# A change to a kernel

A Trainium2 kernel in Tile for eight cores. Each change is traced through the code before it is run; then its result is given, and at the end why.

## The inputs

From the reference program:

~~~python
kernel_name = 'mk_conv_attn_hybrid_d2_conv_nchw256_r2_5ba38e'
~~~

The reference program's inputs, by name, type and shape, before any split over the cores:

~~~text
x: bfloat16 [2, 128, 32, 32]
L0_conv_wq: bfloat16 [128, 128]
L0_conv_bq: bfloat16 [128]
L0_conv_wk: bfloat16 [128, 128]
L0_conv_bk: bfloat16 [128]
L0_conv_wv: bfloat16 [128, 128]
L0_conv_bv: bfloat16 [128]
L0_conv_gamma: bfloat16 [128]
L0_conv_beta: bfloat16 [128]
L1_attn_Wqkv: bfloat16 [128, 3072]
L1_attn_bqkv: bfloat16 [3072]
L1_attn_W0: bfloat16 [1024, 128]
L1_attn_b0: bfloat16 [128]
L1_ffn_Wr: bfloat16 [128, 8]
L1_ffn_br: bfloat16 [8]
L1_ffn_W1: bfloat16 [8, 128, 256]
L1_ffn_b1: bfloat16 [8, 256]
L1_ffn_W2: bfloat16 [8, 256, 128]
L1_ffn_b2: bfloat16 [8, 128]
L1_ffn_gamma: bfloat16 [128]
L1_ffn_beta: bfloat16 [128]
~~~

## The kernel

This version passes the check below.

~~~python
from contextlib import ExitStack
import numpy as np
import ml_dtypes
import concourse.bass as bass
from concourse import mybir
F32 = mybir.dt.float32
BF = mybir.dt.bfloat16
F16 = mybir.dt.float16
AX = mybir.AxisListType
ALU = mybir.AluOpType
ACT = mybir.ActivationFunctionType
GROUPS = [list(range(8))]
SCALE = 128 ** -0.5
NEG = -1.0e30
def input_shard_spec():
    return {"x": ("core_a", None, None, None)}
def conv_mask():
    m = np.arange(1024)[:, None]
    flat = np.arange(49)[None, :] * 1024 + m
    centre, tap = flat // 49, flat % 49
    y = centre // 32 + tap // 7 - 3
    x = centre % 32 + tap % 7 - 3
    ok = (y >= 0) & (y < 32) & (x >= 0) & (x < 32)
    mask = np.full((1024, 1024), NEG, np.float32)
    q = np.broadcast_to(m, flat.shape)
    mask[q[ok], (y * 32 + x)[ok]] = 0.0
    mask = mask.reshape(2, 4, 128, 1024).transpose(1, 2, 0, 3).reshape(4, 128, 2048)
    return mask.astype(ml_dtypes.bfloat16)
def spans(base, third):
    r0 = -(-(base - third) // 3)
    r1 = (base + 1023 - third) // 3
    return r0, r1 - r0 + 1, 3 * r0 + third - base
def pieces(r0, n):
    out, r = [], r0
    while r < r0 + n:
        m = min(r0 + n, (r // 512 + 1) * 512) - r
        out.append((r // 512 % 2, r // 1024 * 512 + r % 512, m, r - r0))
        r += m
    return out
def gather(tc, dst, src):
    gathers(tc, [(dst, src)])
def gathers(tc, pairs):
    with tc.collective(replica_groups=GROUPS, shared_outs=[d for d, _ in pairs], sems=len(pairs)) as cc:
        incs = [
            cc.remote_dma_broadcast_einops(d, s, remote_sem=sem, repeat="R p f -> S p R f")
            for (d, s), sem in zip(pairs, cc.sems)
        ]
        for (d, _), sem, inc in zip(pairs, cc.sems, incs):
            cc.wait_inc(sem, inc, acquire=[d])
def kernel(tc, ins, outs):
    nc = tc.nc
    ET = mybir.EngineType
    pid = nc.partition_id()
    qb = pid % 4
    img = pid // 4
    t_mask = nc.inline_tensor(conv_mask(), name="t_mask")
    tab_np = np.concatenate(
        [
            np.eye(128, dtype=np.float32),
            np.kron(np.eye(32), np.full((4, 4), 0.25)).astype(np.float32),
            np.eye(128).astype(ml_dtypes.bfloat16).view(np.float32),
            np.eye(128, dtype=np.float16).view(np.float32),
        ],
        axis=1,
    )
    t_tab = nc.inline_tensor(tab_np, name="t_tab")
    cls = np.zeros((3, 384), np.float16)
    cls[(1 + np.arange(384)) % 3, np.arange(384)] = 1
    t_cls = nc.inline_tensor(cls, name="t_cls")
    two = np.kron(np.eye(128, 2), np.ones((1, 256))).astype(ml_dtypes.bfloat16)
    t_two = nc.inline_tensor(two, name="t_two")
    with (
        tc.sbuf_pool(name="cst", bufs=1) as cst,
        tc.manual_schedule(engines={ET.PE, ET.DVE, ET.Activation, ET.Pool}),
        ExitStack() as rest,
        ExitStack() as banks,
    ):
        psm = rest.enter_context(tc.psum_pool(name="psm", bufs=2))
        pss = banks.enter_context(tc.psum_pool(name="pss", bufs=3))
        def big(name):
            return pss.tile([128, 1024], F32, name=name, tag="s")
        def bigh(name, dt):
            return pss.tile([128, 2048], dt, name=name, tag="s")
        def small(name, dt=F32):
            return psm.tile([128, 512 if dt is F32 else 1024], dt, name=name, tag="m")
        xt = cst.tile([128, 1024], BF, name="xt")
        xv = ins["x"][0].rearrange("c h w -> c (h w)")
        nc.sync.dma_start(out=xt[:, 0:512], in_=xv[:, 0:512])
        nc.scalar.dma_start(out=xt[:, 512:1024], in_=xv[:, 512:1024])
        wq = cst.tile([128, 128], BF, name="wq")
        wk = cst.tile([128, 128], BF, name="wk")
        wv = cst.tile([128, 128], BF, name="wv")
        nc.scalar.dma_start(out=wq[:], in_=ins["L0_conv_wq"][:, :])
        nc.scalar.dma_start(out=wk[:], in_=ins["L0_conv_wk"][:, :])
        tab = cst.tile([128, 384], F32, name="tab")
        nc.sync.dma_start(out=tab[:], in_=t_tab[:, :])
        id32 = tab[:, 0:128]
        grp_t = tab[:, 128:256]
        idbf = tab[:, 256:320].bitcast(BF)
        id16 = tab[:, 320:384].bitcast(F16)
        nc.scalar.dma_start(out=wv[:], in_=ins["L0_conv_wv"][:, :])
        nc.scalar.preload_act_table_set("natural_log_exp_and_others")
        mask = cst.tile([128, 2, 1024], BF, name="mask")
        nc.sync.dma_start(
            out=mask[:].rearrange("p t k -> p (t k)"),
            in_=t_mask[bass.ds(qb, 1), :, :].rearrange("o p f -> (o p) f"),
        )
        colv = cst.tile([128, 3], BF, name="colv")
        for i, nme in enumerate(("L0_conv_bq", "L0_conv_gamma", "L0_conv_beta")):
            nc.gpsimd.dma_start(out=colv[:, i : i + 1], in_=ins[nme][:].rearrange("(c o) -> c o", o=1))
        wqkv = cst.tile([128, 3, 128, 8], BF, name="wqkv")
        nc.sync.dma_start(out=wqkv[:].rearrange("c t d h -> c (t d h)"), in_=ins["L1_attn_Wqkv"][:, :])
        bqkv = cst.tile([128, 3, 8], BF, name="bqkv")
        nc.sync.dma_start(out=bqkv[:], in_=ins["L1_attn_bqkv"][:].rearrange("(t d h) -> d t h", t=3, h=8))
        w0 = cst.tile([128, 8, 128], BF, name="w0")
        nc.sync.dma_start(out=w0[:], in_=ins["L1_attn_W0"][:, :].rearrange("(d h) o -> d h o", h=8))
        b0b = cst.tile([128, 128], BF, name="b0b")
        nc.sync.dma_start(out=b0b[:], in_=ins["L1_attn_b0"][:].partition_broadcast(128))
        clsm = cst.tile([3, 384], F16, name="clsm")
        nc.sync.dma_start(out=clsm[:], in_=t_cls[:, :])
        w1 = cst.tile([128, 8, 256], BF, name="w1")
        nc.sync.dma_start(out=w1[:], in_=ins["L1_ffn_W1"][:, :, :].rearrange("e d f -> d e f"))
        w2 = cst.tile([128, 8, 2, 2, 128], BF, name="w2")
        nc.sync.dma_start(out=w2[:, :, :, 0, :], in_=ins["L1_ffn_W2"][:, :, :].rearrange("e (k f) d -> f e k d", k=2))
        b1r = cst.tile([128, 8, 128], BF, name="b1r")
        twot = cst.tile([128, 512], BF, name="twot")
        nc.sync.dma_start(out=twot[:], in_=t_two[:, :])
        b2 = cst.tile([1, 8, 128], BF, name="b2")
        nc.sync.dma_start(out=b2[:], in_=ins["L1_ffn_b2"][:, :].rearrange("(o e) d -> o e d", o=1))
        wr = cst.tile([128, 8], BF, name="wr")
        nc.sync.dma_start(out=wr[:], in_=ins["L1_ffn_Wr"][:, :])
        brb = cst.tile([128, 8], BF, name="brb")
        nc.sync.dma_start(out=brb[:], in_=ins["L1_ffn_br"][:].partition_broadcast(128))
        fcol = cst.tile([128, 2], BF, name="fcol")
        nc.sync.dma_start(out=fcol[:, 0:1], in_=ins["L1_ffn_gamma"][:].rearrange("(c o) -> c o", o=1))
        nc.sync.dma_start(out=fcol[:, 1:2], in_=ins["L1_ffn_beta"][:].rearrange("(c o) -> c o", o=1))
        zw = cst.tile([128, 512], BF, name="zw")
        nc.vector.memset(zw[:], 0.0)
        eps5 = cst.tile([128, 1], F32, name="eps5")
        nc.vector.memset(eps5[:], 1e-5)
        ones32 = cst.tile([128, 1], F32, name="ones32")
        nc.vector.memset(ones32[:], 1.0)
        yc0 = cst.tile([128, 2, 256], F16, name="yc0")
        yc = yc0[:, :, 0:128]
        r9 = cst.tile([128, 3, 9], F32, name="r9")
        nc.vector.memset(r9[:], -4.0)
        neg1 = cst.tile([1, 128], BF, name="neg1")
        nc.vector.memset(neg1[:], -1.0)
        ones128 = cst.tile([128, 128], BF, name="ones128")
        nc.vector.memset(ones128[:], 1.0)
        xqb = cst.tile([128, 256], BF, name="xqb")
        for t in range(2):
            nc.gpsimd.tensor_copy(xqb[:, t * 128 : t * 128 + 128], xt[:, bass.ds(qb * 128 + t * 512, 128)])
        ltm = cst.tile([128, 3, 2048], F16, name="ltm")
        ones16 = cst.tile([128, 1], F16, name="ones16")
        nc.vector.memset(ones16[:], 1.0)
        nc.gpsimd.memset(ltm[:].rearrange("c t m -> c (t m)").bitcast(F32), 0.0)
        nc.gpsimd.memset(b1r[:].rearrange("p a b -> p (a b)").bitcast(F32), 0.0)
        nc.gpsimd.memset(yc0[:].rearrange("p a b -> p (a b)").bitcast(F32), 0.0)
        nc.sync.dma_start(out=b1r[0:2, :, :], in_=ins["L1_ffn_b1"][:, :].rearrange("e (k f) -> k e f", k=2))
        wh = cst.tile([128, 3, 128], BF, name="wh")
        nc.gpsimd.tensor_copy(wh[:].unsqueeze(3), wqkv[:, :, :, bass.ds(pid, 1)])
        bh = cst.tile([128, 3], BF, name="bh")
        nc.gpsimd.tensor_copy(bh[:].unsqueeze(2), bqkv[:, :, bass.ds(pid, 1)])
        w0h = cst.tile([128, 128], BF, name="w0h")
        nc.gpsimd.tensor_copy(w0h[:].unsqueeze(1), w0[:, bass.ds(pid, 1), :])
        bh32 = cst.tile([128, 3], F32, name="bh32")
        nc.gpsimd.tensor_copy(bh32[:], bh[:])
        bhs = cst.tile([128, 3], F32, name="bhs")
        nc.gpsimd.tensor_scalar(bhs[:], bh[:], SCALE, None, ALU.mult)
        x1b = cst.tile([128, 2, 128], F32, name="x1b")
        mine = cst.tile([128, 256], F16, name="mine")
        lt = [cst.tile([128, 8, 128], F16, name=f"lt{t}") for t in range(2)]
        ltf = [lt[t][:].rearrange("c r f -> c (r f)") for t in range(2)]
        wv16 = cst.tile([128, 3, 128], F16, name="wv16")
        bw16 = cst.tile([3, 128], F16, name="bw16")
        s_t = [big("s0"), big("s1")]
        def warm(n, dst):
            for _ in range(n):
                nc.tensor.matmul(dst, lhsT=zw[:, 0:128], rhs=zw[:], start=True, stop=True)
        def fill(n, dst):
            for _ in range(n):
                nc.tensor.matmul(dst, lhsT=zw[:, 0:128], rhs=zw[:, 0:128], start=True, stop=True)
        warm(8, s_t[1][:, 0:512])
        gt_ps = small("gt_ps")
        nc.tensor.matmul(gt_ps[:, 0:128], lhsT=wq[:], rhs=wk[:], start=True, stop=True)
        nc.tensor.matmul(gt_ps[:, 128:129], lhsT=wk[:], rhs=colv[:, 0:1], start=True, stop=True)
        st = cst.tile([128, 2, 6], F32, name="st")
        nc.vector.bn_stats(st[:, 0, :], xt[:, 0:512])
        nc.vector.bn_stats(st[:, 1, :], xt[:, 512:1024])
        mv = cst.tile([128, 2], F32, name="mv")
        nc.vector.bn_aggr(mv[:], st[:].rearrange("p a b -> p (a b)"))
        nc.vector.scalar_tensor_tensor(mv[:, 1:2], mv[:, 0:1], mv[:, 0:1], mv[:, 1:2], ALU.mult, ALU.add)
        gs_ps = small("gs_ps")
        nc.tensor.matmul(gs_ps[:, 0:2], lhsT=grp_t, rhs=mv[:], start=True, stop=True)
        gv = cst.tile([128, 3], F32, name="gv")
        nc.vector.scalar_tensor_tensor(
            gv[:, 0:1], gs_ps[:, 0:1], gs_ps[:, 0:1], eps5[:], ALU.mult, ALU.subtract, reverse1=True
        )
        nc.vector.tensor_copy(gv[:, 2:3], gs_ps[:, 0:1])
        rs = cst.tile([128, 1], F32, name="rs")
        nc.scalar.activation(gv[:, 1:2], gs_ps[:, 1:2], ACT.Ln, bias=gv[:, 0:1])
        nc.scalar.activation(rs[:], gv[:, 1:2], ACT.Exp, scale=-0.5)
        def masked(t, hf):
            sl = slice(hf * 512, hf * 512 + 512)
            nc.tensor.matmul(s_t[t][:, sl], lhsT=idbf, rhs=mask[:, t, sl], start=True, stop=False)
        wvt_ps = bigh("wvt_ps", BF)
        nc.tensor.transpose(wvt_ps[:, 0:128], wv[:], idbf)
        wvr = cst.tile([128, 128], F16, name="wvr")
        bg = cst.tile([128, 2], F32, name="bg")
        nc.vector.tensor_copy(bg[:, 0:1], gt_ps[:, 128:129])
        xqn = cst.tile([128, 256], F32, name="xqn")
        nc.vector.tensor_scalar(xqn[:], xqb[:], gv[:, 2:3], None, ALU.subtract)
        gt32 = cst.tile([128, 128], F32, name="gt32")
        nc.scalar.mul(gt32[:], gt_ps[:, 0:128], rs[:])
        nc.scalar.mul(wvr[:], wvt_ps[:, 0:128], rs[:])
        nc.vector.tensor_tensor(bg[:, 1:2], bg[:, 0:1], rs[:], ALU.mult)
        warm(2, s_t[1][:, 0:512])
        masked(0, 0)
        masked(0, 1)
        g_ps = [small(f"g_ps{t}")[:, 0:128] for t in range(2)]
        for t in range(2):
            nc.tensor.matmul(g_ps[t], lhsT=gt32[:], rhs=xqn[:, t * 128 : t * 128 + 128], start=True, stop=True)
        g_hi = cst.tile([128, 2, 128], F16, name="g_hi")
        nc.vector.tensor_scalar(g_hi[:, 0, :], g_ps[0], bg[:, 0:1], rs[:], ALU.add, ALU.mult)
        nc.scalar.activation(g_hi[:, 1, :], g_ps[1], ACT.Identity, bias=bg[:, 1:2], scale=rs[:])
        def logits(g, t):
            for hf in range(2):
                sl = slice(hf * 512, hf * 512 + 512)
                nc.tensor.matmul(s_t[t][:, sl], lhsT=g[:, t, :], rhs=xt[:, sl], start=False, stop=True)
        v16 = cst.tile([128, 8, 128], F16, name="v16")
        v_ps = big("v_ps")
        for kt in range(8):
            nc.tensor.matmul(
                v_ps[:, kt * 128 : kt * 128 + 128], lhsT=xt[:, kt * 128 : kt * 128 + 128], rhs=wvr[:], start=True, stop=True
            )
        nc.scalar.copy(v16[:].rearrange("p a b -> p (a b)"), v_ps[:])
        logits(g_hi, 0)
        masked(1, 0)
        masked(1, 1)
        logits(g_hi, 1)
        p16 = cst.tile([128, 2, 1024], F16, name="p16")
        pt16 = cst.tile([128, 2, 1024], F16, name="pt16")
        sm = cst.tile([128, 2, 4], F32, name="sm")
        dg = cst.tile([128, 2, 128], F16, name="dg")
        pt_ps = [None, None]
        def vmax(t):
            nc.vector.tensor_reduce(sm[:, t, 0:1], s_t[t][:], axis=AX.X, op=ALU.max, negate=True)
        def pexp(t):
            nc.scalar.activation(p16[:, t, :], s_t[t][:], ACT.Exp, bias=sm[:, t, 0:1], accum_out=sm[:, t, 1:2])
        def pdiag(t):
            nc.vector.reciprocal(sm[:, t, 2:3], sm[:, t, 1:2])
            nc.vector.tensor_scalar(dg[:, t, :], id16, sm[:, t, 2:3], None, ALU.mult)
        def ptr(t):
            pt_ps[t] = [big(f"pt_ps{t}{h}") for h in range(2)]
            for kt in range(8):
                nc.tensor.matmul(
                    pt_ps[t][kt // 4][:, kt % 4 * 128 : kt % 4 * 128 + 128],
                    lhsT=p16[:, t, kt * 128 : kt * 128 + 128],
                    rhs=dg[:, t, :],
                    start=True,
                    stop=True,
                )
        def pt_evac(t):
            (nc.scalar.copy if t == 0 else nc.vector.tensor_copy)(pt16[:, t, 0:512], pt_ps[t][0][:, 0:512])
            nc.scalar.copy(pt16[:, t, 512:1024], pt_ps[t][1][:, 0:512])
        def pv(t):
            for kt in range(8):
                nc.tensor.matmul(
                    o_ps[t],
                    lhsT=v16[:, kt, :],
                    rhs=pt16[:, t, kt * 128 : kt * 128 + 128],
                    start=kt == 0,
                    stop=kt == 7,
                )
        vmax(0)
        vmax(1)
        warm(6, big("idle0")[:, 0:512])
        pexp(0)
        pexp(1)
        pdiag(0)
        ptr(0)
        pdiag(1)
        whT_ps = small("whT_ps", BF)
        for t in range(3):
            nc.tensor.transpose(whT_ps[:, t * 128 : t * 128 + 128], wh[:, t, :], idbf)
        whT = cst.tile([128, 3, 128], BF, name="whT")
        pt_evac(0)
        nc.scalar.copy(whT[:].rearrange("p a b -> p (a b)"), whT_ps[:, 0:384])
        ptr(1)
        pt_evac(1)
        o_ps = [small(f"o_ps{t}")[:, 0:128] for t in range(2)]
        pv(0)
        st6 = cst.tile([128, 2, 6], F32, name="st6")
        nc.vector.bn_stats(st6[:, 0, :], o_ps[0])
        pv(1)
        nc.vector.bn_stats(st6[:, 1, :], o_ps[1])
        st96 = cst.tile([128, 8, 12], F32, name="st96")
        gather(tc, st96[:], st6[:].rearrange("p a b -> p (a b)"))
        for e in (0, 4):
            nc.vector.tensor_scalar(w2[:, e : e + 4, :, 1, :], w2[:, e : e + 4, :, 0, :], -1.0, None, ALU.mult)
        gb32 = cst.tile([128, 2], F32, name="gb32")
        nc.vector.tensor_copy(gb32[:], fcol[:])
        br4 = cst.tile([128, 8], F32, name="br4")
        nc.vector.tensor_scalar(br4[:], brb[:], 0.25, None, ALU.mult)
        fc32 = cst.tile([128, 4], F32, name="fc32")
        nc.vector.tensor_copy(fc32[:, 0:2], colv[:, 1:3])
        x1 = cst.tile([128, 2, 128], F32, name="x1")
        xT_ps = [big(f"xT_ps{t}")[:, 0:128] for t in range(2)]
        for t in range(2):
            nc.tensor.matmul(xT_ps[t], lhsT=xqb[:, t * 128 : t * 128 + 128], rhs=idbf, start=True, stop=False)
        idle = big("idle")
        wv_ps = idle[:, 0:512]
        for t in range(3):
            nc.tensor.matmul(wv_ps[:, t * 128 : t * 128 + 128], lhsT=whT[:, t, :], rhs=w0h[:], start=True, stop=True)
        nc.tensor.matmul(wv_ps[0:3, 384:512], lhsT=bh[:], rhs=w0h[:], start=True, stop=True)
        warm(6, idle[:, 512:1024])
        bmv = cst.tile([128, 2], F32, name="bmv")
        nc.vector.bn_aggr(bmv[:], st96[:].rearrange("p a b -> p (a b)"))
        bq = cst.tile([128, 3], F32, name="bq")
        nc.scalar.activation(bq[:, 0:1], bmv[:, 1:2], ACT.Ln, bias=eps5[:])
        nc.scalar.activation(bq[:, 1:2], bq[:, 0:1], ACT.Exp, scale=-0.5)
        nc.vector.tensor_scalar(bq[:, 2:3], bmv[:, 0:1], fc32[:, 0:1], -1.0, ALU.mult, ALU.mult)
        ab = cst.tile([128, 2], F32, name="ab")
        nc.vector.scalar_tensor_tensor(ab[:, 1:2], bq[:, 2:3], bq[:, 1:2], fc32[:, 1:2], ALU.mult, ALU.add)
        nc.vector.tensor_scalar(ab[:, 0:1], bq[:, 1:2], fc32[:, 0:1], None, ALU.mult)
        nc.scalar.activation(x1[:, 0, :], o_ps[0], ACT.Relu, bias=ab[:, 1:2], scale=ab[:, 0:1])
        nc.vector.tensor_scalar(x1[:, 1, :], o_ps[1], ab[:, 0:1], ab[:, 1:2], ALU.mult, ALU.add)
        nc.vector.tensor_scalar(x1[:, 1, :], x1[:, 1, :], 0.0, None, ALU.max)
        nc.scalar.copy(bw16[:], wv_ps[0:3, 384:512])
        nc.scalar.copy(wv16[:].rearrange("p a b -> p (a b)"), wv_ps[:, 0:384])
        ls = cst.tile([128, 2, 6], F32, name="ls")
        lmv = cst.tile([128, 2, 2], F32, name="lmv")
        for t in range(2):
            nc.tensor.matmul(xT_ps[t], lhsT=x1[:, t, :], rhs=id32, start=False, stop=True)
        lr = cst.tile([128, 2, 2], F32, name="lr")
        lt16 = cst.tile([128, 2, 128], F16, name="lt16")
        dl = cst.tile([128, 2, 128], F16, name="dl")
        ltT_ps = [small(f"ltT_ps{t}")[:, 0:128] for t in range(2)]
        def lstats(t):
            nc.vector.bn_stats(ls[:, t, :], xT_ps[t])
            nc.vector.bn_aggr(lmv[:, t, :], ls[:, t, :])
            nc.scalar.activation(lr[:, 0, t : t + 1], lmv[:, t, 1:2], ACT.Ln, bias=eps5[:])
            nc.scalar.activation(lr[:, 1, t : t + 1], lr[:, 0, t : t + 1], ACT.Exp, scale=-0.5)
        def lcentre(t):
            nc.vector.tensor_scalar(lt16[:, t, :], xT_ps[t], lmv[:, t, 0:1], None, ALU.subtract)
        def ldiag(t):
            nc.vector.tensor_scalar(dl[:, t, :], id16, lr[:, 1, t : t + 1], None, ALU.mult)
            nc.tensor.matmul(ltT_ps[t], lhsT=lt16[:, t, :], rhs=dl[:, t, :], start=True, stop=True)
        fill(20, idle[:, 512:640])
        lstats(0)
        lcentre(0)
        lstats(1)
        ldiag(0)
        nc.scalar.copy(mine[:, 0:128], ltT_ps[0])
        lcentre(1)
        ldiag(1)
        nc.vector.tensor_copy(mine[:, 128:256], ltT_ps[1])
        bias_ps = small("bias_ps")
        for i in range(3):
            nc.tensor.matmul(
                bias_ps[:, i * 128 : i * 128 + 128], lhsT=clsm[:, i * 128 : i * 128 + 128], rhs=bw16[:], start=True, stop=True
            )
        bias_t = cst.tile([128, 6, 128], F16, name="bias_t")
        nc.scalar.copy(bias_t[:, 0:3, :].rearrange("p a b -> p (a b)"), bias_ps[:, 0:384])
        nc.gpsimd.tensor_copy(bias_t[:, 3:6, :], bias_t[:, 0:3, :])
        warm(3, idle[:, 512:1024])
        gathers(tc, [(lt[t][:], mine[:, t * 128 : t * 128 + 128]) for t in range(2)])
        for t in range(2):
            nc.vector.tensor_tensor(x1b[:, t, :], xT_ps[t], b0b[:], ALU.add)
        x1T_ps = big("x1T_ps")
        for t in range(2):
            nc.tensor.transpose(x1T_ps[:, t * 128 : t * 128 + 128], x1b[:, t, :], id32)
        x1bT = cst.tile([128, 256], F32, name="x1bT")
        x1bTb = cst.tile([128, 256], F32, name="x1bTb")
        nc.vector.tensor_copy(x1bT[:], x1T_ps[:, 0:256])
        nc.gpsimd.tensor_scalar(x1bTb[:], x1bT[:], gb32[:, 1:2], None, ALU.add)
        sw_ps = big("sw_ps")
        nc.tensor.matmul(sw_ps[:, 0:8], lhsT=ones128[:], rhs=wr[:], start=True, stop=True)
        swr = cst.tile([128, 8], F32, name="swr")
        nc.vector.tensor_copy(swr[:], sw_ps[:, 0:8])
        send = [cst.tile([128, 8, 128], BF, name=f"send{i}") for i in range(2)]
        recv = [cst.tile([128, 8, 128], BF, name=f"recv{i}") for i in range(2)]
        q16 = cst.tile([128, 2, 1024], F16, name="q16")
        k16 = cst.tile([128, 2, 1024], F16, name="k16")
        u16 = cst.tile([128, 4, 4, 128], BF, name="u16")
        md = cst.tile([128, 8, 128], F16, name="md")
        nm = cst.tile([128, 16], F32, name="nm")
        den = cst.tile([128, 16], F32, name="den")
        at = cst.tile([128, 16, 3], F32, name="at")
        dj = cst.tile([128, 128], F16, name="dj")
        pe16 = [cst.tile([128, 1024], F16, name=f"pe16_{i}") for i in range(4)]
        def q_evac(b, t, ps):
            r0, n, n0 = spans(1024 * b, t)
            nc.scalar.activation(q16[:, b, n0 : n0 + 3 * n - 2 : 3], ps[:, 0:n], ACT.Identity, bias=bh32[:, t : t + 1])
        def k_evac(b, t, ps):
            r0, n, n0 = spans(2048 + 1024 * b, t)
            nc.vector.tensor_scalar(
                k16[:, b, n0 : n0 + 3 * n - 2 : 3], ps[:, 0:n], bh32[:, t : t + 1], SCALE, ALU.add, ALU.mult
            )
        def ka_evac(b, t, ps):
            r0, n, n0 = spans(2048 + 1024 * b, t)
            nc.scalar.activation(
                k16[:, b, n0 : n0 + 3 * n - 2 : 3], ps[:, 0:n], ACT.Identity, bias=bhs[:, t : t + 1], scale=SCALE
            )
        def proj(base, t, ps):
            r0, n, n0 = spans(base, t)
            for h, o, m, d in pieces(r0, n):
                nc.tensor.matmul(ps[:, d : d + m], lhsT=wh[:, t, :], rhs=ltf[h][:, o : o + m], start=True, stop=True)
        for t in range(3):
            m0 = (t - 1) % 3
            n = len(range(m0, 2048, 3))
            r0 = 1365 + (1 + m0) // 3
            for h, o, m, d in pieces(r0, n):
                a = m0 + 3 * d
                nc.gpsimd.tensor_copy(ltm[:, t, a : a + 3 * m - 2 : 3], ltf[h][:, o : o + m])
        tiles = [(half, b, b * 8 + 4 * half + i) for half in range(2) for b in range(2) for i in range(4)]
        sc = [None] * 16
        u_ps = [None] * 4
        def score(k):
            _, b, tl = tiles[k]
            lo = (tl - b * 8) * 128
            sc[k] = big(f"sc{k}")
            for hf in range(2):
                sl = slice(hf * 512, hf * 512 + 512)
                nc.tensor.matmul(sc[k][:, sl], lhsT=k16[:, b, lo : lo + 128], rhs=q16[:, b, sl], start=True, stop=True)
        def value(k):
            g, i = k // 4, k % 4
            tl = tiles[k][2]
            if i == 0:
                u_ps[g] = small(f"u_ps{g}")
            dst = u_ps[g][:, i * 128 : i * 128 + 128]
            for t in range(3):
                nc.tensor.matmul(dst, lhsT=ltm[:, t, tl * 128 : tl * 128 + 128], rhs=wv16[:, t, :], start=t == 0, stop=t == 2)
        def vmax2(k):
            nc.vector.tensor_reduce(nm[:, k : k + 1], sc[k][:], axis=AX.X, op=ALU.max, negate=True)
        def exp2(k):
            nc.scalar.activation(pe16[k % 4][:], sc[k][:], ACT.Exp, bias=nm[:, k : k + 1], accum_out=den[:, k : k + 1])
        def own(k):
            _, b, tl = tiles[k]
            lo = (tl - b * 8) * 128
            return pe16[k % 4][:, lo : lo + 128]
        e_ps = [None] * 4
        def pick(k):
            g, i = k // 4, k % 4
            nc.gpsimd.tensor_tensor(md[:, k % 8, :], own(k), id16, ALU.mult)
        def picked(g):
            e_ps[g] = small(f"e_ps{g}")
            for i in range(4):
                nc.tensor.matmul(e_ps[g][:, i : i + 1], lhsT=md[:, (4 * g + i) % 8, :], rhs=ones16[:], start=True, stop=True)
        def u_evac(g):
            c0 = tiles[4 * g][2] % 3
            if g == 3:
                nc.vector.tensor_tensor(
                    u16[:, g, :, :], u_ps[g][:].rearrange("p (a b) -> p a b", a=4), bias_t[:, c0 : c0 + 4, :], ALU.add
                )
                return
            nc.scalar.copy(u16[:, g, :, :].rearrange("p a b -> p (a b)"), u_ps[g][:])
            nc.gpsimd.tensor_tensor(u16[:, g, :, :], u16[:, g, :, :], bias_t[:, c0 : c0 + 4, :], ALU.add)
        def weigh0(g):
            nc.vector.reciprocal(at[:, 4 * g : 4 * g + 4, 0], den[:, 4 * g : 4 * g + 4])
        def weigh(g):
            half, b, g0 = g // 2, g % 2, g * 4
            nc.vector.tensor_tensor(at[:, g0 : g0 + 4, 1], e_ps[g][:, 0:4], at[:, g0 : g0 + 4, 0], ALU.mult)
            nc.gpsimd.tensor_tensor(
                send[half][:, b * 4 : b * 4 + 4, :],
                u16[:, g, :, :],
                at[:, g0 : g0 + 4, 1:2].to_broadcast([128, 4, 128]),
                ALU.mult,
            )
        def weigh_last(k):
            nc.vector.scalar_tensor_tensor(dj[:], own(k), 1.0, id16, ALU.mult, ALU.mult, accum_out=at[:, k, 1:2])
        def inverse(k0, k1):
            nc.vector.reciprocal(at[:, k0:k1, 0], den[:, k0:k1])
        def deliver(k):
            eng = nc.gpsimd if k < 14 else nc.vector
            eng.tensor_scalar(
                send[1][:, k - 8, :], u16[:, 3, k - 12, :], at[:, k, 0:1], at[:, k, 1:2], ALU.mult, ALU.mult
            )
        def exchange(half):
            with tc.collective(replica_groups=GROUPS, shared_outs=[recv[half][:]], sems=1) as cc:
                inc = cc.remote_dma_broadcast_einops(
                    recv[half][:], send[half][:], remote_sem=cc.sems[0], rearrange="R p S f -> S p R f"
                )
                cc.wait_inc(cc.sems[0], inc, acquire=[recv[half][:]])
        kk = [big(f"kk{i}") for i in range(3)]
        kp = {}
        qp = {}
        for half, key in enumerate(("k00", "k01", "k02", "k11", "q02", "q01")):
            (qp if key[0] == "q" else kp)[key[1:]] = kk[half // 2][:, half % 2 * 512 : half % 2 * 512 + 512]
        def kproj(b, t):
            if f"{b}{t}" not in kp:
                kp[f"{b}{t}"] = small(f"kp{b}{t}")
            proj(2048 + 1024 * b, t, kp[f"{b}{t}"])
        def qproj(b, t):
            if f"{b}{t}" not in qp:
                qp[f"{b}{t}"] = small(f"qp{b}{t}")
            proj(1024 * b, t, qp[f"{b}{t}"])
        def qe(b, t):
            q_evac(b, t, qp[f"{b}{t}"])
        def ke(b, t, to=k_evac):
            to(b, t, kp[f"{b}{t}"])
        qproj(0, 0)
        kproj(1, 0)
        qproj(0, 1)
        qproj(0, 2)
        kproj(1, 1)
        qe(0, 0)
        qe(0, 1)
        ke(1, 0)
        qe(0, 2)
        for t in range(3):
            kproj(0, t)
        ke(0, 0)
        ke(0, 1)
        ke(0, 2, ka_evac)
        ke(1, 1)
        qproj(1, 0)
        qproj(1, 1)
        score(0)
        qe(1, 0)
        qe(1, 1)
        qproj(1, 2)
        kproj(1, 2)
        score(1)
        qe(1, 2)
        ke(1, 2, ka_evac)
        score(2)
        after = {2: (0, 1), 3: (2, 3), 5: (4, 5), 6: (6, 7), 8: (8, 9), 9: (10, 11), 11: (12, 13), 12: (14, 15)}
        for k in range(16):
            if k == 15:
                weigh_last(12)
            vmax2(k)
            exp2(k)
            if k < 12:
                pick(k)
            if k in (5, 9, 13):
                picked(k // 4 - 1)
            for j in after.get(k, ()):
                value(j)
            if k + 3 < 16:
                score(k + 3)
            if k in (4, 7, 10):
                u_evac(k // 3 - 1)
            if k in (5, 9, 13):
                weigh0(k // 4 - 1)
            if k in (7, 11, 15):
                weigh(k // 4 - 1)
            if k == 11:
                exchange(0)
            if k == 13:
                warm(5, big("idle2")[:, 0:512])
        t2s = [small(f"t2s{t}") for t in range(2)]
        t2_ps = [t2s[t][:, 0:128] for t in range(2)]
        for t in range(2):
            nc.tensor.matmul(t2_ps[t], lhsT=id32, rhs=x1b[:, t, :], start=True, stop=False)
        inverse(12, 15)
        u_evac(3)
        deliver(12)
        weigh_last(13)
        deliver(13)
        weigh_last(14)
        inverse(15, 16)
        weigh_last(15)
        deliver(14)
        deliver(15)
        exchange(1)
        banks.close()
        t2T = cst.tile([128, 256], BF, name="t2T")
        t2Tb = cst.tile([128, 256], F32, name="t2Tb")
        dr = cst.tile([128, 2, 128], F16, name="dr")
        rb = cst.tile([128, 2, 128], BF, name="rb")
        pc = cst.tile([128, 2, 8], BF, name="pc")
        lr3 = cst.tile([128, 2], F32, name="lr3")
        ls3 = cst.tile([128, 2, 6], F32, name="ls3")
        lm3 = cst.tile([128, 2, 2], F32, name="lm3")
        ln3 = cst.tile([128, 2], F32, name="ln3")
        xxT = cst.tile([128, 256], F16, name="xxT")
        dmy = cst.tile([1, 1], F32, name="dmy")
        p3 = banks.enter_context(tc.psum_pool(name="p3", bufs=1, reuse_waits="tile"))
        def bank(name, tag, bufs):
            return p3.tile([128, 512], F32, name=name, tag=tag, bufs=bufs)
        h_ps = [None] * 8
        def bias1(e):
            if h_ps[e] is None:
                h_ps[e] = bank(f"h_ps{e}", "h", 4)
            nc.tensor.matmul(h_ps[e][:], lhsT=b1r[:, e, :], rhs=twot[:], start=True, stop=False)
        t2T_ps = bank("t2T_ps", "y", 1)
        xxT_ps = bank("xxT_ps", "x", 1)
        def resid(t):
            for r in range(8):
                nc.tensor.matmul(t2_ps[t], lhsT=idbf, rhs=recv[t][:, r, :], start=False, stop=r == 7)
        def resid_t(t):
            sl = slice(t * 128, t * 128 + 128)
            for r in range(8):
                nc.tensor.matmul(t2T_ps[:, sl], lhsT=recv[t][:, r, :], rhs=idbf, start=r == 0, stop=r == 7)
        def norm(t):
            sl = slice(t * 128, t * 128 + 128)
            nc.vector.bn_stats(ls3[:, t, :], t2_ps[t])
            nc.vector.bn_aggr(lm3[:, t, :], ls3[:, t, :])
            nc.scalar.activation(ln3[:, t : t + 1], lm3[:, t, 1:2], ACT.Ln, bias=eps5[:])
            nc.scalar.activation(lr3[:, t : t + 1], ln3[:, t : t + 1], ACT.Exp, scale=-0.5)
            nc.vector.tensor_scalar(yc[:, t, :], t2_ps[t], lm3[:, t, 0:1], None, ALU.subtract)
            nc.vector.tensor_tensor(t2T[:, sl], t2T_ps[:, sl], x1bT[:, sl], ALU.add)
            nc.scalar.activation(rb[:, t, :], ln3[:, t : t + 1].to_broadcast([128, 128]), ACT.Exp, scale=-0.5)
        def scaled(t):
            nc.vector.tensor_scalar(dr[:, t, :], id16, lr3[:, t : t + 1], None, ALU.mult)
        def logit(t):
            sl = slice(t * 128, t * 128 + 128)
            nc.tensor.matmul(t2s[0][:, 128 + 8 * t : 136 + 8 * t], lhsT=t2T[:, sl], rhs=wr[:], start=True, stop=True)
            nc.vector.scalar_tensor_tensor(
                pc[:, t, :], swr[:], lm3[:, t, 0:1], t2s[0][:, 128 + 8 * t : 136 + 8 * t], ALU.mult, ALU.subtract
            )
        def xpose(t):
            sl = slice(t * 128, t * 128 + 128)
            nc.tensor.matmul(xxT_ps[:, sl], lhsT=yc[:, t, :], rhs=dr[:, t, :], start=True, stop=True)
            nc.vector.tensor_copy(xxT[:, sl], xxT_ps[:, sl])
        resid(0)
        resid_t(0)
        norm(0)
        scaled(0)
        h_ps[2] = bank("h_ps2", "h", 4)
        warm(4, h_ps[2][:])
        bias1(0)
        resid(1)
        resid_t(1)
        norm(1)
        nc.scalar.activation(dmy[:], ones32[0:1, :], ACT.Gelu)
        logit(0)
        xpose(0)
        bias1(1)
        scaled(1)
        logit(1)
        bias1(2)
        xpose(1)
        fill(2, t2s[1][:, 256:384])
        for t in range(2):
            nc.tensor.matmul(t2s[0][:, 160:168], lhsT=rb[:, t, :], rhs=pc[:, t, :], start=t == 0, stop=t == 1)
        bias1(3)
        pl = cst.tile([128, 8], F32, name="pl")
        nc.vector.scalar_tensor_tensor(pl[:], t2s[0][:, 160:168], -1.0 / 1024, br4[:], ALU.mult, ALU.add)
        fill(4, t2s[1][:, 256:384])
        pls = cst.tile([128, 8, 8], F32, name="pls")
        gather(tc, pls[:], pl[:])
        hh = cst.tile([128, 8, 2, 256], BF, name="hh")
        def expert(e):
            if e >= 4:
                bias1(e)
            for k in range(2):
                nc.tensor.matmul(
                    h_ps[e][:, k * 256 : k * 256 + 256],
                    lhsT=w1[:, e, k * 128 : k * 128 + 128],
                    rhs=xxT[:],
                    start=False,
                    stop=k == 1,
                )
            nc.scalar.activation(hh[:, e, :, :].rearrange("p a b -> p (a b)"), h_ps[e][:], ACT.Gelu)
        lg = cst.tile([128, 2, 8], F32, name="lg")
        rt = cst.tile([128, 16], F32, name="rt")
        th = cst.tile([128, 4, 16], F32, name="th")
        for e in range(6):
            expert(e)
            if e == 1:
                nc.vector.tensor_reduce(lg[:], pls[:].rearrange("p (i r) e -> p i e r", i=2), axis=AX.X, op=ALU.add)
                nc.vector.tensor_reduce(rt[:, 0:2], lg[:], axis=AX.X, op=ALU.max)
                nc.vector.tensor_tensor(lg[:], lg[:], rt[:, 0:2].unsqueeze(2).to_broadcast([128, 2, 8]), ALU.subtract)
                nc.scalar.activation(th[:, 0, :], lg[:].rearrange("p a b -> p (a b)"), ACT.Tanh, scale=0.5)
        nc.vector.tensor_scalar(th[:, 1, :], th[:, 0, :], -1.0, 1.0, ALU.mult, ALU.add)
        rc = r9[:, 0:2, :]
        nc.vector.reciprocal(rc[:, :, 0:8], th[:, 1, :].rearrange("p (a b) -> p a b", a=2))
        nc.vector.tensor_reduce(rt[:, 2:4], rc, axis=AX.X, op=ALU.add)
        nc.vector.reciprocal(rt[:, 4:6], rt[:, 2:4])
        ex = cst.tile([128, 2, 8], F32, name="ex")
        nc.vector.scalar_tensor_tensor(
            ex[:], rc[:, :, 0:8], 0.5, rt[:, 4:6].unsqueeze(2).to_broadcast([128, 2, 8]), ALU.subtract, ALU.mult
        )
        ld = cst.tile([128, 2, 8], F32, name="ld")
        nc.vector.tensor_tensor(ld[:, 0, :], ex[:, 0, :], ex[:, 1, :], ALU.add)
        nc.vector.reciprocal(ld[:, 1, :], ld[:, 0, :])
        vt = cst.tile([128, 16], F32, name="vt")
        vd = cst.tile([128, 8], F32, name="vd")
        idx = cst.tile([128, 8], mybir.dt.uint32, name="idx")
        nc.vector.scalar_tensor_tensor(
            vt[:, 0:8].unsqueeze(1), ld[:, 1:2, :], 1024.0 / 320.0, ex[:, bass.ds(img, 1), :], ALU.min, ALU.mult
        )
        nc.vector.max(vt[:, 8:16], vt[:, 0:8])
        nc.vector.max_index(idx[:], vt[:, 8:16], vt[:, 0:8])
        nc.vector.tensor_scalar(vd[:], vt[:, 8:16], vt[:, 8:9], None, ALU.subtract)
        expert(6)
        nc.scalar.activation(th[:, 3, 0:8], vd[:], ACT.Tanh, scale=0.5 * 320.0 / 1024.0)
        expert(7)
        sd_ps = [bank(f"sd_ps{t}", "h", 4) for t in range(2)]
        s_ps = [sd_ps[t][:, 0:128] for t in range(2)]
        d_ps = [sd_ps[t][:, 128:256] for t in range(2)]
        for t in range(2):
            nc.tensor.matmul(sd_ps[t][:, 0:256], lhsT=dr[:, t, :], rhs=yc0[:, t, :], start=True, stop=False)
        why = "an index of max_index over 8 values"
        _, top = nc.values_load_multi_w_load_instructions(
            idx[0:1, 0:2], engines=(ET.PE,), min_val=0, max_val=7, skip_runtime_bounds_check_because=why
        )
        e0, e1 = (bass.ds(v, 1) for v in top)
        nc.vector.tensor_tensor(t2Tb[:], t2T_ps[:, 0:256], x1bTb[:], ALU.add)
        e2 = cst.tile([128, 4, 8], F32, name="e2")
        nc.vector.tensor_scalar(e2[:, 0, :], th[:, 3, 0:8], -1.0, 1.0, ALU.mult, ALU.add)
        nc.vector.reciprocal(r9[:, 2, 0:8], e2[:, 0, :])
        nc.vector.tensor_reduce(rt[:, 7:8], r9[:, 2, :], axis=AX.X, op=ALU.add)
        nc.vector.tensor_scalar(e2[:, 1, 0:1], r9[:, 2, 0:1], r9[:, 2, 1:2], 0.5, ALU.subtract, ALU.mult)
        nc.vector.reciprocal(rt[:, 8:9], rt[:, 7:8])
        nc.scalar.activation(e2[:, 2, 0:1], e2[:, 1, 0:1], ACT.Tanh, scale=rt[:, 8:9])
        lso = cst.tile([128, 2, 6], F32, name="lso")
        lmo = cst.tile([128, 2, 2], F32, name="lmo")
        lno = cst.tile([128, 2], F32, name="lno")
        lro = cst.tile([128, 2], F32, name="lro")
        z = cst.tile([128, 2, 128], F16, name="z")
        dz = cst.tile([128, 2, 128], F16, name="dz")
        fin = cst.tile([128, 256], BF, name="fin")
        zs = cst.tile([128, 2, 128], F32, name="zs")
        ss = cst.tile([128, 2, 128], F32, name="ss")
        def biases(t):
            for dst, sign, e in ((d_ps[t], neg1[:], e1), (s_ps[t], ones128[0:1, :], e1), (d_ps[t], ones128[0:1, :], e0)):
                nc.tensor.matmul(dst, lhsT=sign, rhs=b2[:, e, :].rearrange("p o f -> p (o f)"), start=False, stop=False)
        def experts(t):
            sl = slice(t * 128, t * 128 + 128)
            for k in range(2):
                nc.tensor.matmul(
                    d_ps[t],
                    lhsT=hh[:, e0, k, sl].rearrange("p o f -> p (o f)"),
                    rhs=w2[:, e0, k, 0, :].rearrange("p o f -> p (o f)"),
                    start=False,
                    stop=False,
                )
            for k in range(2):
                nc.tensor.matmul(
                    sd_ps[t][:, 0:256],
                    lhsT=hh[:, e1, k, sl].rearrange("p o f -> p (o f)"),
                    rhs=w2[:, e1, k, :, :].rearrange("p o s f -> p (o s f)"),
                    start=False,
                    stop=k == 1,
                )
        def settle(t):
            (nc.scalar.copy if t else nc.vector.tensor_copy)(ss[:, t, :], s_ps[t])
        def mix(t):
            nc.vector.scalar_tensor_tensor(zs[:, t, :], d_ps[t], e2[:, 3, 0:1], ss[:, t, :], ALU.mult, ALU.add)
        def moments(t):
            nc.vector.bn_stats(lso[:, t, :], zs[:, t, :])
        def rstd(t):
            nc.vector.bn_aggr(lmo[:, t, :], lso[:, t, :])
            nc.scalar.activation(lno[:, t : t + 1], lmo[:, t, 1:2], ACT.Ln, bias=eps5[:])
            nc.scalar.activation(lro[:, t : t + 1], lno[:, t : t + 1], ACT.Exp, scale=-0.5)
        def centre(t):
            nc.gpsimd.tensor_scalar(z[:, t, :], zs[:, t, :], lmo[:, t, 0:1], None, ALU.subtract)
        def spread(t):
            nc.vector.tensor_scalar(dz[:, t, :], id16, lro[:, t : t + 1], None, ALU.mult)
        def finish(t):
            sl = slice(t * 128, t * 128 + 128)
            zT = small(f"zT{t}")[:, 0:128]
            nc.tensor.matmul(zT, lhsT=z[:, t, :], rhs=dz[:, t, :], start=True, stop=True)
            nc.vector.scalar_tensor_tensor(fin[:, sl], zT, gb32[:, 0:1], t2Tb[:, sl], ALU.mult, ALU.add)
        nc.scalar.preload_act_table_set("natural_log_exp_and_others")
        biases(0)
        biases(1)
        experts(0)
        nc.vector.tensor_scalar(e2[:, 3, 0:1], e2[:, 2, 0:1], 0.5, 0.5, ALU.mult, ALU.add)
        settle(0)
        experts(1)
        mix(0)
        settle(1)
        moments(0)
        rstd(0)
        centre(0)
        mix(1)
        moments(1)
        spread(0)
        rstd(1)
        centre(1)
        finish(0)
        spread(1)
        finish(1)
        fall = [cst.tile([128, 8, 128], BF, name=f"fall{t}") for t in range(2)]
        gathers(tc, [(fall[t][:], fin[:, t * 128 : t * 128 + 128]) for t in range(2)])
        for t in range(2):
            for b in range(2):
                nc.sync.dma_start(
                    out=outs[0][b].rearrange("c h w -> c (h w)")[:, t * 512 : t * 512 + 512],
                    in_=fall[t][:, 4 * b : 4 * b + 4, :].rearrange("c r f -> c (r f)"),
                )
~~~

## The check

Each version is built for the chip and then run in the instruction-level simulator with its race detector on. The run must end, and the outputs must be finite and agree with the reference within bounds. A version can fail by a data race, a semaphore race, a deadlock, NaN or inf, wrong values, a read of memory that it has not written, or a refusal by the build. The simulator fills memory that was never written with NaN and refuses most reads of bytes that still belong to an earlier tile. Tile gives a tile its slot at its first write; tiles of one tag take their slots in the order in which the code first writes them, while other ready work may be reordered; a deadlock over slots is found when the kernel is built.

## Change 1, to the kernel above

~~~diff
--- before.py
+++ after.py
@@ -64,7 +64,7 @@
         axis=1,
     )
     t_tab = nc.inline_tensor(tab_np, name="t_tab")
-    cls = np.zeros((3, 384), np.float16)
+    cls = np.zeros((128, 384), np.float16)
     cls[(1 + np.arange(384)) % 3, np.arange(384)] = 1
     t_cls = nc.inline_tensor(cls, name="t_cls")
     two = np.kron(np.eye(128, 2), np.ones((1, 256))).astype(ml_dtypes.bfloat16)
@@ -116,7 +116,7 @@
         nc.sync.dma_start(out=w0[:], in_=ins["L1_attn_W0"][:, :].rearrange("(d h) o -> d h o", h=8))
         b0b = cst.tile([128, 128], BF, name="b0b")
         nc.sync.dma_start(out=b0b[:], in_=ins["L1_attn_b0"][:].partition_broadcast(128))
-        clsm = cst.tile([3, 384], F16, name="clsm")
+        clsm = cst.tile([128, 384], F16, name="clsm")
         nc.sync.dma_start(out=clsm[:], in_=t_cls[:, :])
         w1 = cst.tile([128, 8, 256], BF, name="w1")
         nc.sync.dma_start(out=w1[:], in_=ins["L1_ffn_W1"][:, :, :].rearrange("e d f -> d e f"))
@@ -173,7 +173,8 @@
         lt = [cst.tile([128, 8, 128], F16, name=f"lt{t}") for t in range(2)]
         ltf = [lt[t][:].rearrange("c r f -> c (r f)") for t in range(2)]
         wv16 = cst.tile([128, 3, 128], F16, name="wv16")
-        bw16 = cst.tile([3, 128], F16, name="bw16")
+        bw16 = cst.tile([128, 128], F16, name="bw16")
+        nc.gpsimd.memset(bw16[:].bitcast(F32), 0.0)
         s_t = [big("s0"), big("s1")]
         def warm(n, dst):
             for _ in range(n):
@@ -327,7 +328,7 @@
         nc.scalar.activation(x1[:, 0, :], o_ps[0], ACT.Relu, bias=ab[:, 1:2], scale=ab[:, 0:1])
         nc.vector.tensor_scalar(x1[:, 1, :], o_ps[1], ab[:, 0:1], ab[:, 1:2], ALU.mult, ALU.add)
         nc.vector.tensor_scalar(x1[:, 1, :], x1[:, 1, :], 0.0, None, ALU.max)
-        nc.scalar.copy(bw16[:], wv_ps[0:3, 384:512])
+        nc.scalar.copy(bw16[0:3, :], wv_ps[0:3, 384:512])
         nc.scalar.copy(wv16[:].rearrange("p a b -> p (a b)"), wv_ps[:, 0:384])
         ls = cst.tile([128, 2, 6], F32, name="ls")
         lmv = cst.tile([128, 2, 2], F32, name="lmv")
@@ -356,16 +357,8 @@
         lcentre(1)
         ldiag(1)
         nc.vector.tensor_copy(mine[:, 128:256], ltT_ps[1])
-        bias_ps = small("bias_ps")
-        for i in range(3):
-            nc.tensor.matmul(
-                bias_ps[:, i * 128 : i * 128 + 128], lhsT=clsm[:, i * 128 : i * 128 + 128], rhs=bw16[:], start=True, stop=True
-            )
-        bias_t = cst.tile([128, 6, 128], F16, name="bias_t")
-        nc.scalar.copy(bias_t[:, 0:3, :].rearrange("p a b -> p (a b)"), bias_ps[:, 0:384])
-        nc.gpsimd.tensor_copy(bias_t[:, 3:6, :], bias_t[:, 0:3, :])
+        gathers(tc, [(lt[t][:], mine[:, t * 128 : t * 128 + 128]) for t in range(2)])
         warm(3, idle[:, 512:1024])
-        gathers(tc, [(lt[t][:], mine[:, t * 128 : t * 128 + 128]) for t in range(2)])
         for t in range(2):
             nc.vector.tensor_tensor(x1b[:, t, :], xT_ps[t], b0b[:], ALU.add)
         x1T_ps = big("x1T_ps")
@@ -383,12 +376,12 @@
         recv = [cst.tile([128, 8, 128], BF, name=f"recv{i}") for i in range(2)]
         q16 = cst.tile([128, 2, 1024], F16, name="q16")
         k16 = cst.tile([128, 2, 1024], F16, name="k16")
-        u16 = cst.tile([128, 4, 4, 128], BF, name="u16")
+        u16 = cst.tile([128, 3, 4, 128], BF, name="u16")
         md = cst.tile([128, 8, 128], F16, name="md")
         nm = cst.tile([128, 16], F32, name="nm")
         den = cst.tile([128, 16], F32, name="den")
         at = cst.tile([128, 16, 3], F32, name="at")
-        dj = cst.tile([128, 128], F16, name="dj")
+        dj = cst.tile([128, 2, 128], F16, name="dj")
         pe16 = [cst.tile([128, 1024], F16, name=f"pe16_{i}") for i in range(4)]
         def q_evac(b, t, ps):
             r0, n, n0 = spans(1024 * b, t)
@@ -428,10 +421,11 @@
             g, i = k // 4, k % 4
             tl = tiles[k][2]
             if i == 0:
-                u_ps[g] = small(f"u_ps{g}")
+                u_ps[g] = small(f"u_ps{g}") if g < 3 else big("u_ps3")
             dst = u_ps[g][:, i * 128 : i * 128 + 128]
+            nc.tensor.matmul(dst, lhsT=clsm[:, tl % 3 * 128 : tl % 3 * 128 + 128], rhs=bw16[:], start=True, stop=False)
             for t in range(3):
-                nc.tensor.matmul(dst, lhsT=ltm[:, t, tl * 128 : tl * 128 + 128], rhs=wv16[:, t, :], start=t == 0, stop=t == 2)
+                nc.tensor.matmul(dst, lhsT=ltm[:, t, tl * 128 : tl * 128 + 128], rhs=wv16[:, t, :], start=False, stop=t == 2)
         def vmax2(k):
             nc.vector.tensor_reduce(nm[:, k : k + 1], sc[k][:], axis=AX.X, op=ALU.max, negate=True)
         def exp2(k):
@@ -444,19 +438,12 @@
         def pick(k):
             g, i = k // 4, k % 4
             nc.gpsimd.tensor_tensor(md[:, k % 8, :], own(k), id16, ALU.mult)
-        def picked(g):
+        def picked(g, n=4):
             e_ps[g] = small(f"e_ps{g}")
-            for i in range(4):
+            for i in range(n):
                 nc.tensor.matmul(e_ps[g][:, i : i + 1], lhsT=md[:, (4 * g + i) % 8, :], rhs=ones16[:], start=True, stop=True)
         def u_evac(g):
-            c0 = tiles[4 * g][2] % 3
-            if g == 3:
-                nc.vector.tensor_tensor(
-                    u16[:, g, :, :], u_ps[g][:].rearrange("p (a b) -> p a b", a=4), bias_t[:, c0 : c0 + 4, :], ALU.add
-                )
-                return
             nc.scalar.copy(u16[:, g, :, :].rearrange("p a b -> p (a b)"), u_ps[g][:])
-            nc.gpsimd.tensor_tensor(u16[:, g, :, :], u16[:, g, :, :], bias_t[:, c0 : c0 + 4, :], ALU.add)
         def weigh0(g):
             nc.vector.reciprocal(at[:, 4 * g : 4 * g + 4, 0], den[:, 4 * g : 4 * g + 4])
         def weigh(g):
@@ -469,14 +456,15 @@
                 ALU.mult,
             )
         def weigh_last(k):
-            nc.vector.scalar_tensor_tensor(dj[:], own(k), 1.0, id16, ALU.mult, ALU.mult, accum_out=at[:, k, 1:2])
+            nc.vector.scalar_tensor_tensor(dj[:, k - 14, :], own(k), 1.0, id16, ALU.mult, ALU.mult, accum_out=at[:, k, 1:2])
         def inverse(k0, k1):
             nc.vector.reciprocal(at[:, k0:k1, 0], den[:, k0:k1])
         def deliver(k):
-            eng = nc.gpsimd if k < 14 else nc.vector
-            eng.tensor_scalar(
-                send[1][:, k - 8, :], u16[:, 3, k - 12, :], at[:, k, 0:1], at[:, k, 1:2], ALU.mult, ALU.mult
-            )
+            src = u_ps[3][:, (k - 12) * 128 : (k - 11) * 128]
+            if k < 14:
+                nc.vector.tensor_scalar(send[1][:, k - 8, :], src, at[:, k, 1:2], None, ALU.mult)
+            else:
+                nc.vector.tensor_scalar(send[1][:, k - 8, :], src, at[:, k, 0:1], at[:, k, 1:2], ALU.mult, ALU.mult)
         def exchange(half):
             with tc.collective(replica_groups=GROUPS, shared_outs=[recv[half][:]], sems=1) as cc:
                 inc = cc.remote_dma_broadcast_einops(
@@ -526,13 +514,11 @@
         qe(1, 2)
         ke(1, 2, ka_evac)
         score(2)
-        after = {2: (0, 1), 3: (2, 3), 5: (4, 5), 6: (6, 7), 8: (8, 9), 9: (10, 11), 11: (12, 13), 12: (14, 15)}
+        after = {2: (0, 1), 3: (2, 3), 5: (4, 5), 6: (6, 7), 8: (8, 9), 9: (10, 11), 13: (12, 13, 14, 15)}
         for k in range(16):
-            if k == 15:
-                weigh_last(12)
             vmax2(k)
             exp2(k)
-            if k < 12:
+            if k < 14:
                 pick(k)
             if k in (5, 9, 13):
                 picked(k // 4 - 1)
@@ -549,20 +535,20 @@
             if k == 11:
                 exchange(0)
             if k == 13:
-                warm(5, big("idle2")[:, 0:512])
+                warm(4, u_ps[3][:, 512:1024])
+        picked(3, 2)
         t2s = [small(f"t2s{t}") for t in range(2)]
         t2_ps = [t2s[t][:, 0:128] for t in range(2)]
         for t in range(2):
             nc.tensor.matmul(t2_ps[t], lhsT=id32, rhs=x1b[:, t, :], start=True, stop=False)
         inverse(12, 15)
-        u_evac(3)
+        weigh_last(14)
+        nc.vector.tensor_tensor(at[:, 12:14, 1], e_ps[3][:, 0:2], at[:, 12:14, 0], ALU.mult)
         deliver(12)
-        weigh_last(13)
         deliver(13)
-        weigh_last(14)
+        deliver(14)
         inverse(15, 16)
         weigh_last(15)
-        deliver(14)
         deliver(15)
         exchange(1)
         banks.close()
@@ -602,7 +588,7 @@
             nc.scalar.activation(lr3[:, t : t + 1], ln3[:, t : t + 1], ACT.Exp, scale=-0.5)
             nc.vector.tensor_scalar(yc[:, t, :], t2_ps[t], lm3[:, t, 0:1], None, ALU.subtract)
             nc.vector.tensor_tensor(t2T[:, sl], t2T_ps[:, sl], x1bT[:, sl], ALU.add)
-            nc.scalar.activation(rb[:, t, :], ln3[:, t : t + 1].to_broadcast([128, 128]), ACT.Exp, scale=-0.5)
+            nc.gpsimd.tensor_copy(rb[:, t, :], lr3[:, t : t + 1].to_broadcast([128, 128]))
         def scaled(t):
             nc.vector.tensor_scalar(dr[:, t, :], id16, lr3[:, t : t + 1], None, ALU.mult)
         def logit(t):
@@ -614,31 +600,34 @@
         def xpose(t):
             sl = slice(t * 128, t * 128 + 128)
             nc.tensor.matmul(xxT_ps[:, sl], lhsT=yc[:, t, :], rhs=dr[:, t, :], start=True, stop=True)
+        def xevac(t):
+            sl = slice(t * 128, t * 128 + 128)
             nc.vector.tensor_copy(xxT[:, sl], xxT_ps[:, sl])
         resid(0)
         resid_t(0)
         norm(0)
         scaled(0)
         h_ps[2] = bank("h_ps2", "h", 4)
-        warm(4, h_ps[2][:])
+        warm(3, h_ps[2][:])
+        logit(0)
+        xpose(0)
+        xevac(0)
         bias1(0)
         resid(1)
         resid_t(1)
         norm(1)
         nc.scalar.activation(dmy[:], ones32[0:1, :], ACT.Gelu)
-        logit(0)
-        xpose(0)
         bias1(1)
         scaled(1)
         logit(1)
         bias1(2)
         xpose(1)
-        fill(2, t2s[1][:, 256:384])
         for t in range(2):
             nc.tensor.matmul(t2s[0][:, 160:168], lhsT=rb[:, t, :], rhs=pc[:, t, :], start=t == 0, stop=t == 1)
         bias1(3)
         pl = cst.tile([128, 8], F32, name="pl")
         nc.vector.scalar_tensor_tensor(pl[:], t2s[0][:, 160:168], -1.0 / 1024, br4[:], ALU.mult, ALU.add)
+        xevac(1)
         fill(4, t2s[1][:, 256:384])
         pls = cst.tile([128, 8, 8], F32, name="pls")
         gather(tc, pls[:], pl[:])
@@ -748,7 +737,7 @@
             nc.scalar.activation(lno[:, t : t + 1], lmo[:, t, 1:2], ACT.Ln, bias=eps5[:])
             nc.scalar.activation(lro[:, t : t + 1], lno[:, t : t + 1], ACT.Exp, scale=-0.5)
         def centre(t):
-            nc.gpsimd.tensor_scalar(z[:, t, :], zs[:, t, :], lmo[:, t, 0:1], None, ALU.subtract)
+            (nc.vector if t else nc.gpsimd).tensor_scalar(z[:, t, :], zs[:, t, :], lmo[:, t, 0:1], None, ALU.subtract)
         def spread(t):
             nc.vector.tensor_scalar(dz[:, t, :], id16, lro[:, t : t + 1], None, ALU.mult)
         def finish(t):
~~~

### Trace

1. Hunks in order.
- `cls`, `clsm`: from 3 rows to 128. `bw16`: from 3 rows to 128, with a Pool memset; ACT writes rows 0:3.
- `bias_ps` (tag m) and `bias_t` are removed; the `lt` gathers move ahead of `warm(3, idle...)`.
- `u16` goes from 4 groups to 3; `dj` gets two planes.
- `value`: a bias matmul opens each group; `u_ps[3]` moves to tag s.
- `picked` takes `n`; `u_evac` loses its bias add; `weigh_last` indexes `k - 14`; `deliver` reads PSUM on DVE.
- Loop: values 12..15 at k=13, `pick` up to 13, `idle2` replaced by `u_ps3`'s second half. The tail adds `picked(3, 2)` and is reordered.
- `rb` becomes a Pool copy; `xpose` is split, and `logit(0)`/`xpose(0)`/`xevac(0)` move ahead of `resid(1)`. One warm and `fill(2)` go. `centre(1)` moves to DVE.

2. Bias matmul operands. `clsm[:, tl % 3 * 128 : ...]` is [128,128] F16 and `bw16[:]` is [128,128] F16, so K=128. Could rows 3..127 be NaN? `np.zeros((128, 384))` is loaded whole by DMA, and `nc.gpsimd.memset(bw16[:].bitcast(F32), 0.0)` covers 64 F32 words on all 128 partitions. ACT overwrites rows 0:3 later, with tracked overlap. Every byte has a writer, and the extra products are 0·0.

3. Does the bias class match? Formerly tile i of a group took `bias_t[:, c0 + i]`, which is class block (c0+i) mod 3, with c0 the group's first tl mod 3. For g=3, tl = 12..15, giving classes 0,1,2,0; the new `tl % 3` gives 0,1,2,0. For g=1, tl = 8..11 gives 2,0,1,2 both ways. Values agree.

4. Accumulation in `value`. Per dst, one matmul has `start=True`, then three have `start=False`. By the PSUM page of the Trainium skill, the start clears written bits across the 2 KiB bank. Does that harm neighbouring columns? Tile i completes all four matmuls before tile i+1 starts, and clearing leaves data intact. No open group is broken.

5. Tag s has 3 slots of 4 KiB. Scores occupy it in order: sc0..sc2 before the loop, sc(k+3) in trip k, sc15 in trip 12. Trip 13 first writes `u_ps3` by `value(12)`. Live then are sc14 and sc15; sc13's only readers are `vmax2(13)` and `exp2(13)`, issued earlier in the same trip and independent of PE's values. The slot frees. `warm(4, u_ps3[:, 512:1024])` uses only the tile's second bank, and no reader touches it.

6. Tag m has 2 slots. First writes: u_ps0 (k=2), e_ps0 and u_ps1 (k=5), u_ps2 (k=8), e_ps1 (k=9), e_ps2 (k=13), e_ps3, t2s0, t2s1.
- u_ps1 needs `u_evac(0)` at k=4. u_ps2 finds u_ps1 (`u_evac(1)`, k=7) or e_ps0 (`weigh(0)`, k=7) released.
- e_ps1 and e_ps2 follow those releases and `u_evac(2)` at k=10. e_ps3 takes e_ps1's slot after `weigh(1)`, k=11.
- t2s0 takes e_ps2's after `weigh(2)`, k=15. t2s1 needs e_ps3's.

7. Deadlock at t2s1? The reader of e_ps3, `tensor_tensor(at[:, 12:14, 1], e_ps[3][:, 0:2], ...)`, stands after the t2s matmuls in code. It is on DVE behind `inverse(12, 15)` and `weigh_last(14)`, which need den and pe16 from ACT, and it needs `picked(3, 2)`, ahead of t2s1 on PE. None needs t2s1, so PE waits for DVE and the wait ends. The earlier version had the same shape, with u_ps3 released by the later `u_evac(3)`, so a release after the claim in code is also accepted there.

8. Tail indices. `picked(3, 2)` reads `md` planes (12+i)%8 = 4,5; `pick(12)` and `pick(13)` write planes 4,5, after `picked(1)` at k=9 consumed group 1's. `own(12)` and `own(13)` sit in pe16[0], pe16[1], not rewritten since no exp 16 exists. `weigh_last` is called only with 14 and 15: dj planes 0 and 1; the calls for 12 and 13 are gone.

9. Tail values. `at[:,12:14,1]` = picked diagonal × 1/den; `deliver(12)`, `deliver(13)` multiply u by it alone. `deliver(14)` uses at[14,0] from `inverse(12, 15)` and at[14,1] from `weigh_last(14)`, both earlier on DVE; `deliver(15)` follows `inverse(15, 16)` and `weigh_last(15)`. send[1] planes 4..7 come from deliver, 0..3 from `weigh(2)`. Each DVE instruction has at most one PSUM tensor input, as the skill's PSUM page requires. `u16` is indexed only by g = 0..2.

10. Is `u_ps3` still held when `p3` opens? `banks.close()` follows `deliver(15)` and `exchange(1)`. With `reuse_waits="tile"`, first writes of p3 tiles wait for the releases of pss tiles, and no deliver needs p3. The wait is one-way.

11. `logit(0)` early writes `t2s[0][:, 128:136]` with start, in the bank of `t2_ps[0]`. Is that sum still open? `resid(0)` ended it at r=7, and `t2_ps[1]` lies in another tile. The matmul also needs `t2T`, the last DVE operation of `norm(0)`, so PSUM reads of that bank have finished. `pc[:, 0]` needs swr and lm3[0], both present.

12. `xpose(0)` needs `dr[:, 0]`, from `scaled(0)` before it. `xevac(0)` reads columns 0:128; `xpose(1)` writes 128:256 of the same bank, and Tile orders that same-tensor bank pair. `xevac(1)` stands after `pl` and before `expert(0)`, so both halves of `xxT` precede their reader. h tiles keep their order 2,0,1,3.

13. `rb`: `nc.gpsimd.tensor_copy(rb[:, t, :], lr3[...].to_broadcast([128, 128]))` touches SBUF only and casts F32 to BF; lr3 is the same Exp of -0.5·ln3 the ACT line computed. Value unchanged; Pool stays away from PSUM.

14. `centre(1)` on DVE follows `rstd(1)`'s bn_aggr on that queue. `finish(0)`'s DVE read waits for PE, which waits for Pool's z[0] and DVE's earlier `spread(0)`; nothing circles back.

15. Moved gathers: both `mine` halves are written before them, and `warm(3, idle...)` touches only `idle`. Removing `bias_ps` only frees a slot; no printed reader of `bias_t` remains. SBUF shrinks: bias_t (1536 B) and one u16 group (1024 B) go, dj adds 256 B.

16. Weighing: no fault was found. The riskiest new access is t2s1's claim of e_ps3's slot before its reader appears in code; `weigh_last(14)` and the `at[:, 12:14, 1]` line on DVE need nothing after it on PE, which closes it. Next is `u_ps3` in tag s, closed by `exp2(13)`. A pass is expected.

Verdict before the run: it passes the check (chance of passing: 90 in 100).

### Result

The version passed the check.

## Why change 1 passed

A near version deadlocked:

~~~text
concourse.bass_interp.DeadlockException: Deadlock detected!
Tile t2s1_701 (needed by I-703, InstMatmult from kernel.py::542) is waiting for a slot of tag 'm' of pool 'psm' (bufs=2); all of that tag's slots are held by t2s0_700, u_ps3_647.
If the tiles on a line above must be live at the same time, raise bufs= for their tag or give some of them another tag.
Core 0, ins I-705, InstMatmult from kernel.py::444 deadlocked waiting for instruction I-703, InstMatmult from kernel.py::542 to start in instruction I-705
Core 0, ins I-706, InstMatmult from kernel.py::444 deadlocked waiting for instruction I-703, InstMatmult from kernel.py::542 to start in instruction I-706
[cut]
~~~

From that version to this one:

~~~diff
--- before.py
+++ after.py
@@ -422,5 +422,5 @@
             tl = tiles[k][2]
             if i == 0:
-                u_ps[g] = small(f"u_ps{g}")
+                u_ps[g] = small(f"u_ps{g}") if g < 3 else big("u_ps3")
             dst = u_ps[g][:, i * 128 : i * 128 + 128]
             nc.tensor.matmul(dst, lhsT=clsm[:, tl % 3 * 128 : tl % 3 * 128 + 128], rhs=bw16[:], start=True, stop=False)
@@ -515,5 +515,5 @@
         ke(1, 2, ka_evac)
         score(2)
-        after = {2: (0, 1), 3: (2, 3), 5: (4, 5), 6: (6, 7), 8: (8, 9), 9: (10, 11), 11: (12, 13), 12: (14, 15)}
+        after = {2: (0, 1), 3: (2, 3), 5: (4, 5), 6: (6, 7), 8: (8, 9), 9: (10, 11), 13: (12, 13, 14, 15)}
         for k in range(16):
             vmax2(k)
@@ -536,10 +536,10 @@
                 exchange(0)
             if k == 13:
-                warm(5, big("idle2")[:, 0:512])
+                warm(4, u_ps[3][:, 512:1024])
+        picked(3, 2)
         t2s = [small(f"t2s{t}") for t in range(2)]
         t2_ps = [t2s[t][:, 0:128] for t in range(2)]
         for t in range(2):
             nc.tensor.matmul(t2_ps[t], lhsT=id32, rhs=x1b[:, t, :], start=True, stop=False)
-        picked(3, 2)
         inverse(12, 15)
         weigh_last(14)
~~~

The weakest place is tag `m`, with `bufs=2`, at the tail. Tiles of one tag are first written in code order, and the message shows later PE matmuls waiting for I-703 to start, so a matmul waiting for a slot of `m` holds the first writes of that tag behind it.

In the near version the late `m` tiles come in the order `u_ps3`, `e_ps2`, `t2s0`, `t2s1`, then `e_ps3`. `weigh(2)` frees `e_ps2`, so `t2s0` gets a slot. `t2s1` then needs the slot of `u_ps3`. That tile is read last by the `deliver` calls; `deliver(12)` needs `at[:, 12:14, 1]`, which is computed from `e_ps[3]`. `picked(3, 2)` writes `e_ps3` and stood after the `t2s` matmuls. The message names the slot part of this, and the chain through `deliver(12)` is read from the code: `t2s1_701` waits, `t2s0_700` and `u_ps3_647` hold the slots, and I-705 and I-706, likely the two `picked(3, 2)` matmuls, wait behind I-703.

Here `big("u_ps3")` puts that tile in tag `s`, where `exp2(13)` ends the use of `sc13`'s slot. `picked(3, 2)` precedes `t2s`, so `t2s0` and `t2s1` wait only for `weigh(2)` and the `at[:, 12:14, 1]` line, which need no later PE work.

With the `big` line alone, `e_ps3` would still queue behind both `t2s` tiles, whose release needs `exchange(1)`, and so the deliveries (not run).

On a chip. No chip run of this version is shown, and a pass in the simulator leaves that open.

The trace in hindsight. Step 7 decided it: `picked(3, 2)` stands ahead of `t2s1` on PE, and the DVE reader that frees `e_ps3` needs nothing later from PE. Steps 5 and 6 complete it with `u_ps3` in tag `s` and the order of first writes in tag `m`. Step 10 leaned on how `reuse_waits="tile"` behaves, which the printed code does not define. The pass settles that doubt for the build and the simulator, and also the early `logit(0)` in the bank of `t2s[0]`.

To carry over. When a tail tile in a two-slot PSUM tag starts to depend on another tile of that tag, list the tag's first writes in code order and check that no tile's release needs a matmul queued behind the one waiting for its slot.
